# A change to a kernel

A Trainium2 kernel in Tile for eight cores. Each change is traced through the code before it is run; then its result is given, and at the end why.

## The inputs

From the reference program:

~~~python
kernel_name = 'mk_xattn_ffn_d1_seqx_r4_d55149'
~~~

The reference program's inputs, by name, type and shape, before any split over the cores:

~~~text
x: bfloat16 [16, 128, 512]
ctx_1024: bfloat16 [16, 128, 256]
fside_BxSx2_0: bfloat16 [16, 128, 2]
L0_xattn_Wq: bfloat16 [512, 512]
L0_xattn_Wkv: bfloat16 [256, 1024]
L0_xattn_Wout: bfloat16 [512, 512]
L0_xattn_bout: bfloat16 [512]
L0_ffn_gate_w: bfloat16 [16, 512]
L0_ffn_bias: bfloat16 [16]
L0_ffn_shared_w1: bfloat16 [352, 512]
L0_ffn_shared_w3: bfloat16 [352, 512]
L0_ffn_shared_w2: bfloat16 [512, 352]
L0_ffn_w1: bfloat16 [16, 352, 512]
L0_ffn_w3: bfloat16 [16, 352, 512]
L0_ffn_w2: bfloat16 [16, 512, 352]
~~~

## The kernel

This version passes the check below. Parts that the changes do not touch are left out, as marked.

~~~python
import math
import numpy as np
from concourse import bass, mybir
BF = mybir.dt.bfloat16
F32 = mybir.dt.float32
I32 = mybir.dt.int32
U32 = mybir.dt.uint32
ALU = mybir.AluOpType
ACT = mybir.ActivationFunctionType
AX = mybir.AxisListType
E_ = mybir.EngineType
NCORE = 8
H = 512
I = 352
E = 16
# ... lines 16 to 21 stand in the diff
    return {
        "x": (ax, None, None),
        "ctx_1024": (ax, None, None),
# ... lines 25 to 31 stand in the diff
    freq[1, :, 0] = -f
    freq[1, :, 1] = f
    k[:, 0:16] = freq.reshape(-1)
    k[:, 16:24] = math.pi / 2
    p = np.arange(128)
    k[:, 33] = (p // 16) % 2
    k[:, 32] = 1 - k[:, 33]
    k[:, 34] = p
# ... lines 40 to 45 stand in the diff
    out = outs[0]
    groups = [list(range(NCORE))]
    NU = SLOTS + 1
    NP = SLOTS // 2
    with (
        tc.sbuf_pool(name="const", bufs=1) as cp,
        tc.sbuf_pool(name="work", bufs=2) as wp,
        tc.sbuf_pool(name="wts", bufs=1) as rp,
        tc.psum_pool(name="pbig", bufs=3) as pbig,
        tc.psum_pool(name="pav", bufs=3) as pav,
        tc.psum_pool(name="pt", bufs=2) as pt,
    ):
        bias_bc = cp.tile([128, E], BF, name="bias_bc")
        nc.sync.dma_start(out=bias_bc[:], in_=ins["L0_ffn_bias"][:].unsqueeze(0).broadcast_to([128, E]))
        pos = cp.tile([128, NB, 2], BF, name="pos")
# ... lines 61 to 67 stand in the diff
        nc.scalar.dma_start(out=c_sb[:], in_=ins["ctx_1024"].rearrange("b p f -> p b f"))
        wkv = cp.tile([128, 2, 1024], BF, name="wkv")
        nc.sync.dma_start(out=wkv[:], in_=ins["L0_xattn_Wkv"].rearrange("(t p) n -> p t n", p=128))
        wq = cp.tile([128, 4, H], BF, name="wq")
        nc.scalar.dma_start(out=wq[:], in_=ins["L0_xattn_Wq"].rearrange("(t p) n -> p t n", p=128))
        pid = nc.sync.partition_id()
        zz = cp.tile([128, 512], BF, name="zz")
        nc.vector.memset(zz[:], 0.0)
        ident = cp.tile([128, 128], BF, name="ident")
        nc.gpsimd.memset(ident[:], 0.0)
        nc.gpsimd.affine_select(
            out=ident[:], in_=ident[:], pattern=[[-1, 128]], compare_op=ALU.not_equal, fill=1.0, base=0, channel_multiplier=1
        )
        ones = cp.tile([1, 128], BF, name="ones")
        nc.gpsimd.memset(ones[:], 1.0)
        onec = cp.tile([128, 1], BF, name="onec")
        nc.gpsimd.memset(onec[:], 1.0)
        iot = cp.tile([128, E], F32, name="iot")
        nc.gpsimd.iota(iot[:], pattern=[[1, E]], base=0, channel_multiplier=0, allow_small_or_imprecise_dtypes=True)
        def warm(n):
            for _ in range(n):
                w = pbig.tile([128, 512], F32, tag="big", name="warm")
# ... lines 90 to 94 left out
        with tc.manual_schedule(engines={E_.PE, E_.DVE, E_.Activation, E_.Pool}):
            bias_f = cp.tile([128, E], F32, name="bias_f")
            nc.vector.tensor_copy(bias_f[:], bias_bc[:])
            sbias = cp.tile([128, E], F32, name="sbias")
            sidx = cp.tile([128, E], U32, name="sidx")
            bias_r = cp.tile([128, E], F32, name="bias_r")
            nc.vector.max(sbias[:, 0:8], bias_f[:])
            nc.vector.max_index(sidx[:, 0:8], sbias[:, 0:8], bias_f[:])
            pos_f = cp.tile([128, NB, 2], F32, name="pos_f")
            nc.vector.tensor_copy(pos_f[:], pos[:])
            srec = rp.tile([128, NCORE, I + 192], BF, name="srec")
            prec = [rp.tile([128, NCORE, 2 * I + 384], BF, name=f"prec{q}") for q in range(NP)]
            def w13_ap(u, j, kt, o, n):
                if u == 0:
                    return srec[:, j * 4 + kt, o : o + n]
                q, hf = divmod(u - 1, 2)
                return prec[q][:, hf * 4 + kt, j * I + o : j * I + o + n]
            def w2_ap(u, it, n, h0, hn):
                if u == 0:
                    return srec[0:n, h0 // 64 : (h0 + hn) // 64, I + it * 64 : I + (it + 1) * 64]
                q, hf = divmod(u - 1, 2)
                o = 2 * I + it * 128
                return prec[q][0:n, hf * 4 + h0 // 128 : hf * 4 + (h0 + hn) // 128, o : o + 128]
            kcol = nc.sync.snap((pid % 4) * 128)
            half = nc.sync.snap(pid // 4)
            sn13 = rp.tile([88, 2, 4, 128], BF, name="sn13")
            sn2 = rp.tile([64, I], BF, name="sn2")
            for j, n in enumerate(("L0_ffn_shared_w1", "L0_ffn_shared_w3")):
                nc.sync.dma_start(out=sn13[:, j], in_=ins[n][:, bass.ds(kcol, 128)].rearrange("(j p) h -> p j h", p=88))
            nc.sync.dma_start(out=sn2[:], in_=ins["L0_ffn_shared_w2"][bass.ds(pid * 64, 64), :])
            pn = []
            for q in range(NP):
                e = nc.values_load(
                    sidx[0:1, bass.ds(half + 2 * q, 1)],
                    engines=[mybir.EngineType.SP],
                    min_val=0,
                    max_val=E - 1,
                    skip_runtime_bounds_check_because="index of a value within 16 biases",
                )
                n13 = rp.tile([88, 2, 4, 128], BF, name=f"pn13_{q}")
                n2 = rp.tile([128, I], BF, name=f"pn2_{q}")
                for j, n in enumerate(("L0_ffn_w1", "L0_ffn_w3")):
                    nc.sync.dma_start(
                        out=n13[:, j],
                        in_=ins[n][bass.ds(e, 1), :, bass.ds(kcol, 128)].rearrange("a (j p) h -> p (a j) h", p=88),
                    )
                nc.sync.dma_start(out=n2[:], in_=ins["L0_ffn_w2"][bass.ds(e, 1), bass.ds(kcol, 128), :].rearrange("a h i -> (a h) i"))
                pn.append((n13, n2))
            wout = cp.tile([128, 4, H], BF, name="wout")
            nc.sync.dma_start(out=wout[:], in_=ins["L0_xattn_Wout"].rearrange("(t p) n -> p t n", p=128))
            ssend = rp.tile([128, I + 192], BF, name="ssend")
            psend = [rp.tile([128, 2 * I + 384], BF, name=f"psend{q}") for q in range(NP)]
            nc.gpsimd.memset(ssend[96:128, I + 128 : I + 192], 0.0)
            for t in psend:
                nc.gpsimd.memset(t[96:128, 2 * I + 256 : 2 * I + 384], 0.0)
            pidp = nc.tensor.partition_id()
            hoff = nc.tensor.snap((pidp // 4) * 512)
            ang = cp.tile([128, NB, 2, 2, 4, 2], F32, name="ang")
            for d in range(2):
                nc.vector.tensor_mul(
                    ang[:, :, :, d].rearrange("p b t f c -> p b t (f c)"),
                    kc[:, 0:16].rearrange("p (t f) -> p t f", t=2).unsqueeze(1).broadcast_to([128, NB, 2, 8]),
                    pos_f[:, :, d : d + 1].unsqueeze(3).broadcast_to([128, NB, 2, 8]),
# ... lines 158 to 163 left out
            ki = cp.tile([128, 64], I32, name="ki")
            nc.vector.tensor_scalar(kf[:], angf, 1.0 / (2 * math.pi), None, ALU.mult)
# ... lines 166 to 169 left out
            sidx_f = cp.tile([128, E], F32, name="sidx_f")
            nc.vector.tensor_copy(sidx_f[:], sidx[:])
            red = cp.tile([128, 64], F32, name="red")
            nc.vector.scalar_tensor_tensor(red[:], kf[:], -2 * math.pi, angf, ALU.mult, ALU.add)
            perm = cp.tile([E, E], BF, name="perm")
            nc.vector.tensor_scalar(perm[:], sidx_f[0:E, :], iopf[0:E, :], None, ALU.is_equal)
            nc.vector.tensor_scalar(red[:], red[:], math.pi, -math.pi, ALU.min, ALU.max)
            tab = cp.tile([128, NB, 2, 16], BF, name="tab")
            nc.scalar.activation(tab[:].rearrange("p b t f -> p (b t f)"), red[:], ACT.Sin)
            nc.scalar.preload_act_table_set("exp_and_others")
            gate = cp.tile([E, H], BF, name="gate")
            nc.scalar.dma_start(out=gate[:], in_=ins["L0_ffn_gate_w"][:, :])
            bout = cp.tile([1, H], BF, name="bout")
            nc.scalar.dma_start(out=bout[:], in_=ins["L0_xattn_bout"][:].unsqueeze(0))
            mva = [cp.tile([128, 2], F32, name=f"mva{b}") for b in range(NB)]
            rsa = [cp.tile([128, 1], F32, name=f"rsa{b}") for b in range(NB)]
            def ln1_stats(b):
                st = wp.tile([128, 6], F32, tag="lnst", name="st")
                nc.vector.bn_stats(st[:], x_sb[:, b])
# ... lines 189 to 195 stand in the diff
                nc.gpsimd.tensor_copy(selm[:], ident[0:E, 0:E].unsqueeze(2).broadcast_to([E, E, 128]))
            selm = cp.tile([E, E, 128], BF, name="selm")
# ... lines 198 to 211 stand in the diff
            flag = cp.tile([1, 1], I32, name="flag")
            def tslot():
                return pt.tile([128, 512], BF, tag="t", name="pt")[:]
            cps, xps = {}, {}
            def c_pe(b):
                cps[b] = tslot()[:, 0:256].rearrange("p (t c) -> p t c", t=2)
                for t in range(2):
                    nc.tensor.transpose(cps[b][:, t, :], c_sb[:, b, t * 128 : (t + 1) * 128], ident[:])
            def c_dve(b):
                nc.vector.tensor_copy(cT[b][:], cps[b])
            def proj_k(b, nf=0):
                pk = pav.tile([128, H], F32, tag="a", name=f"pk{b}")
                fil(pk[:], nf)
                for t in range(2):
                    nc.tensor.matmul(pk[:], cT[b][:, t, :], wkv[:, t, 0:512], start=(t == 0), stop=(t == 1))
                nc.scalar.copy(raw[f"k{b}"][:], pk[:])
            def xn_dve(b):
                xps[b] = wp.tile([128, H], BF, tag="xn", name=f"xn{b}")
                nc.vector.tensor_scalar(xps[b][:], x_sb[:, b], mva[b][:, 0:1], rsa[b][:], ALU.subtract, ALU.mult)
            def x_pe(b):
                xn = xps[b]
                xps[b] = tslot().rearrange("p (t c) -> p t c", t=4)
                for t in range(4):
                    nc.tensor.transpose(xps[b][:, t, :], xn[:, t * 128 : (t + 1) * 128], ident[:])
            def x_dve(b):
                nc.vector.tensor_copy(xT[b][:], xps[b])
            def proj_q(b, nf=0):
                pq = pav.tile([128, H], F32, tag="a", name=f"pq{b}")
# ... lines 240 to 242 left out
                nc.scalar.copy(raw[f"q{b}"][:], pq[:])
            def front_v(b):
                pv = pav.tile([128, H], F32, tag="a", name=f"pv{b}")
                for t in range(2):
                    nc.tensor.matmul(pv[:], cT[b][:, t, :], wkv[:, t, 512:1024], start=(t == 0), stop=(t == 1))
                nc.scalar.copy(vaug[b][:, :, 0:16], pv[:].rearrange("p (h d) -> p h d", d=16))
            rots, pTs = {}, {}
            def rope_dve(nm, b, mid=None):
                r = raw[nm]
                m1 = wp.tile([128, H], BF, tag="m1", name=f"m1{nm}")
                m2 = wp.tile([128, NH, 8, 2], BF, tag="m2", name=f"m2{nm}")
                nc.vector.tensor_mul(
                    m1[:].rearrange("p (a c) -> p a c", c=16),
                    r[:].rearrange("p (a c) -> p a c", c=16),
                    tab[:, b, 0].unsqueeze(1).broadcast_to([128, NH, 16]),
# ... lines 258 to 260 left out
                for c in range(2):
                    nc.vector.tensor_mul(m2[:, :, :, c], rw[:, :, :, 1 - c], ts[:, :, c].unsqueeze(1).broadcast_to([128, NH, 8]))
                if mid:
                    mid()
                rots[nm] = rot = wp.tile([128, H], BF, tag="rot", name=f"rot{nm}")
                nc.vector.tensor_add(rot[:], m1[:], m2[:].rearrange("p a b c -> p (a b c)"))
            def rope_pe(nm):
                pTs[nm] = pT = tslot().rearrange("p (t c) -> p t c", t=4)
                for c in range(4):
                    nc.tensor.transpose(pT[:, c, :], rots[nm][:, c * 128 : (c + 1) * 128], ident[:])
            def k_even(b):
                nc.scalar.mul(kE[b][:], pTs[f"k{b}"], mask_e)
            def k_odd_act(b):
                nc.scalar.mul(kO[b][:], pTs[f"k{b}"], mask_o)
            def k_even_dve(b):
                nc.vector.tensor_scalar(kE[b][:], pTs[f"k{b}"], mask_e, None, ALU.mult)
            def k_odd(b):
                nc.vector.tensor_scalar(kO[b][:], pTs[f"k{b}"], mask_o, None, ALU.mult)
            def q_done(b):
                nc.vector.tensor_copy(qT[b][:], pTs[f"q{b}"])
            def gates():
                pg = tslot().bitcast(F32)[:, 0:64].rearrange("p (t c) -> p t c", t=4)
                for c in range(4):
                    nc.tensor.matmul(pg[:, c, :], gate[:, c * 128 : (c + 1) * 128], perm[:], start=True, stop=True)
                nc.vector.tensor_copy(gT[:], pg)
            shp = {}
            def shared_pe():
                shp[0] = wbf = pt.tile([128, 544], BF, tag="t", name="p13s")
                p13 = wbf[:, 0:352].rearrange("p (a b) -> p a b", a=4)
                flat = sn13[:].rearrange("p a j h -> p (a j h)")
                for j in range(4):
                    nc.tensor.transpose(p13[:, j, :], flat[:, bass.ds(hoff + j * 128, 128)], ident[0:88, 0:88])
                p2 = wbf[:, 352:544].rearrange("p (a b) -> p a b", a=3)
                for j, (o, n) in enumerate(ITILES):
                    nc.tensor.transpose(p2[0:n, j, :], sn2[:, o : o + n], ident[0:64, 0:64])
            def shared_send(cc):
                wbf = shp[0]
                nc.scalar.copy(ssend[:, 0 : I + 128], wbf[:, 0 : I + 128])
                nc.scalar.copy(ssend[0:96, I + 128 : I + 192], wbf[0:96, I + 128 : I + 192])
                inc = cc.remote_dma_broadcast_einops(srec[:], ssend[:], remote_sem=cc.sems[0], repeat="R p f -> S p R f")
                cc.wait_inc(cc.sems[0], inc, acquire=[srec[:]])
            p2s, p13s = {}, {}
            def pair_pe(q):
                n13, n2 = pn[q]
                p13s[q] = pt.tile([128, 704], BF, tag="t", name="p13")
                p13 = p13s[q][:].rearrange("p (a b c) -> p a b c", a=2, b=4)
                for a in range(2):
                    for j in range(4):
                        nc.tensor.transpose(p13[:, a, j, :], n13[:, a, j, :], ident[0:88, 0:88])
                p2s[q] = p2 = tslot()[:, 0:384].rearrange("p (a b) -> p a b", a=3)
                for j, (o, n) in enumerate(ITILES):
                    nc.tensor.transpose(p2[0:n, j, :], n2[:, o : o + n], ident[:])
            def pair_send(cc, q, cp13, cp2):
                d, p2 = psend[q], p2s[q]
                cp13(d[:, 0 : 2 * I], p13s[q][:])
                cp2(d[:, 2 * I : 2 * I + 256], p2[:, 0:2, :].rearrange("p a b -> p (a b)"))
                cp2(d[0:96, 2 * I + 256 : 2 * I + 384], p2[0:96, 2, :])
# ... lines 318 to 323 stand in the diff
                fil(lgs[0][:].rearrange("p a b c -> p (a b c)"), nf)
                for c2 in range(2):
                    c = cpair * 2 + c2
                    for par, kk in ((0, kE[b]), (1, kO[b])):
                        for t in range(2):
                            g = j % 2 * 2 + t
                            nc.tensor.matmul(
                                lgs[t][:, c2, par, :],
                                kk[32 * g : 32 * g + 32, c, :],
                                qT[b][32 * g : 32 * g + 32, c, :],
                                start=True,
                                stop=True,
                                tile_position=(32 * g, 0),
                            )
                for t in range(2):
                    exs[2 * j + t] = wp.tile([128, 2, 2, 128], BF, tag="ex", name="ex", bufs=6)
                    nc.scalar.activation(exs[2 * j + t][:], lgs[t][:], ACT.Exp, scale=0.25)
            def vpair(j):
                values(2 * j)
                values(2 * j + 1)
            def values(i):
                b, cpair, g = i // 8, i // 4 % 2, i % 4
                if g == 0:
                    avs[i // 4] = pav.tile([128, 16, 17], F32, tag="a", name=f"av{i // 4}")
                av = avs[i // 4]
                for c2 in range(2):
                    for par in range(2):
                        hl = c2 * 8 + g * 2 + par
                        nc.tensor.matmul(
                            av[:, hl, :], exs[i][:, c2, par, :], vaug[b][:, cpair * 16 + hl, :], start=True, stop=True
                        )
            def norm(b, cpair):
                av = avs[b * 2 + cpair]
                rec = recs[:, b * 2 + cpair, :]
                nc.vector.reciprocal(rec, av[:, :, 16])
                nc.vector.tensor_mul(
                    attn[b][:, cpair * 256 : (cpair + 1) * 256].rearrange("p (h d) -> p h d", d=16),
                    av[:, :, 0:16],
# ... lines 362 to 382 stand in the diff
                nc.vector.bn_stats(st[:], po[:])
# ... lines 384 to 407 stand in the diff
                rt = wp.tile([128, E], F32, tag="rt", name="rt")
                nc.vector.scalar_tensor_tensor(rt[:], sc[:], 0.5, sbias[:], ALU.mult, ALU.add)
                m8 = wp.tile([128, 8], F32, tag="m8", name="m8")
                i8 = wp.tile([128, 8], U32, tag="i8", name="i8")
                f8 = wp.tile([128, 2], F32, tag="f8", name="f8")
                nc.vector.max(m8[:], rt[:])
                nc.vector.max_index(i8[:], m8[:], rt[:])
                nc.vector.tensor_copy(f8[:], i8[:, 0:2])
                mk = wp.tile([128, E], F32, tag="mk", name="mk")
                nc.vector.tensor_scalar(mk[:], iot[:], f8[:, 0:1], None, ALU.is_equal)
                nc.vector.scalar_tensor_tensor(mk[:], iot[:], f8[:, 1:2], mk[:], ALU.is_equal, ALU.add)
                sel = wp.tile([128, E], F32, tag="sel", name="sel")
# ... lines 420 to 426 stand in the diff
                bad = wp.tile([128, 1], F32, tag="bad", name="bad")
                nc.vector.tensor_scalar(cl[:], rf, 1e-20, 1e15, ALU.max, ALU.min)
                nc.vector.scalar_tensor_tensor(cl[:], cl[:], 1.0, rf, ALU.mult, ALU.not_equal, accum_out=bad[:])
                nc.vector.tensor_copy(cbt[:, 1, E : E + 1], bad[:])
            def count_flag():
                pc = tslot().bitcast(F32)[0:1, 0 : E + 1]
                for b in range(NB):
                    nc.tensor.matmul(pc, onec[:], cbt[:, b, :], start=(b == 0), stop=(b == NB - 1))
                cnt = wp.tile([1, E + 1], F32, tag="cnt", name="cnt")
                nc.vector.scalar_tensor_tensor(cnt[:], pc, 0.0, kc[0:1, 52 : 52 + E + 1], ALU.not_equal, ALU.mult)
# ... lines 437 to 444 stand in the diff
            turn = [0]
            def up(u, b0, nb, between=None, defer=False):
# ... lines 447 to 457 stand in the diff
                    turn[0] ^= 1
                    if turn[0]:
                        pab = pbig.tile([128, 2, n_tok], F32, tag="big", name="pab")
                    else:
                        pab = pav.tile([128, 2, n_tok], F32, tag="a", name="pab")
                    for j in range(2):
                        for kt in range(4):
                            nc.tensor.matmul(
                                pab[0:n, j, :], w13_ap(u, j, kt, o, n), hTf[:, kt, tok], start=(kt == 0), stop=(kt == 3)
                            )
                    s = wp.tile([128, n_tok], BF, tag="s", name="s", bufs=4)
                    nc.scalar.activation(s[0:n], pab[0:n, 0, :], ACT.Silu)
                    def mults(s=s, n=n, it=it, pab=pab):
                        if u > 0:
                            nc.vector.tensor_mul(s[0:n], s[0:n], cw[0:n])
                        nc.vector.tensor_mul(
                            hh[u][0:n, it, b0 : b0 + nb, :].rearrange("p b t -> p (b t)"), s[0:n], pab[0:n, 1, :]
                        )
                    late.append(mults)
                    if not defer:
# ... lines 478 to 520 stand in the diff
                    ln2(b)
                    hn_dve(b)
                    x1_out(b)
# ... lines 524 to 531 stand in the diff
                    engines=[E_.SP],
                    min_val=0,
# ... lines 534 to 594 stand in the diff
                    f()
            with tc.collective(
                replica_groups=groups, shared_outs=[srec[:]] + [t[:] for t in prec], sems=NP + 1
            ) as cc:
                ln1_stats(0)
                c_pe(0)
                c_dve(0)
                c_pe(1)
                ln1_stats(1)
                xn_dve(0)
                c_dve(1)
                pool_setup()
                proj_k(0, 2)
                x_pe(0)
                proj_k(1, 2)
                x_dve(0)
                rope_dve("k0", 0)
                proj_q(0, 2)
                shared_pe()
# ... lines 614 to 638 left out
                norm(0, 0)
# ... lines 640 to 647 left out
                norm(0, 1)
                lpair(5)
                vpair(4)
                out_half(0, 1)
                lpair(6)
                pair_pe(1)
                pair_send(cc, 1, dve, dve)
                ln2(0)
                vpair(5)
                norm(1, 0)
                hn_dve(0)
                lpair(7)
                out_pre(1)
                out_half(1, 0)
                vpair(6)
                h_out(0)
                route(0)
                nc.scalar.preload_act_table(ACT.Silu)
                x1_out(0)
                pair_pe(2)
# ... lines 668 to 695 stand in the diff
            every = [cp.tile([128, NCORE, HC], BF, name=f"every{i}") for i in range(2 * NB)]
            outv = out.rearrange("(r b) p (c f) -> b c p r f", r=NCORE, b=NB, c=2)
            with tc.collective(replica_groups=groups, shared_outs=[t[:] for t in every], sems=2 * NB) as cc:
                for b in range(NB):
                    for u in range(NU - 2, NU):
                        up(u, b, 1)
                    for c in range(2):
                        i = b * 2 + c
                        y = pav.tile([128, HC], F32, tag="a", name=f"y{i}")
                        for u in range(NU):
                            for it, (o, n) in enumerate(ITILES):
                                nc.tensor.matmul(
                                    y[:],
                                    hh[u][0:n, it, b, :],
                                    w2_ap(u, it, n, c * HC, HC),
                                    start=(u == 0 and it == 0),
                                    stop=(u == NU - 1 and it == 2),
                                )
                        nc.vector.tensor_add(osb[i][:], y[:], x1[b][:, c * HC : (c + 1) * HC])
                        inc = cc.remote_dma_broadcast_einops(every[i][:], osb[i][:], remote_sem=cc.sems[i], repeat="R p f -> S p R f")
                        cc.wait_inc(cc.sems[i], inc, acquire=[every[i][:]])
            for b in range(NB):
                for c in range(2):
                    nc.sync.dma_start(out=outv[b, c], in_=every[b * 2 + c][:])
~~~

## The check

Each version is built for the chip and then run in the instruction-level simulator with its race detector on. The run must end, and the outputs must be finite and agree with the reference within bounds. A version can fail by a data race, a semaphore race, a deadlock, NaN or inf, wrong values, a read of memory that it has not written, or a refusal by the build. The simulator fills memory that was never written with NaN and refuses most reads of bytes that still belong to an earlier tile. Tile gives a tile its slot at its first write; tiles of one tag take their slots in the order in which the code first writes them, while other ready work may be reordered; a deadlock over slots is found when the kernel is built. The race detector takes semaphore waits and drains, with what follows from them, as order. Queue order serves between TensorE's matmuls and transposes, except in the row-tile case below; on another engine it does not order a compute instruction's write after an earlier compute instruction's read, whatever the distance. It also counts as data races, when nothing orders them, two engines on one PSUM bank and 32-partition quadrant, reads included; two matmuls from different row tiles of one tiling mode into one bank and quadrant; and two Pool instructions in which different Q7 cores both read or both write the same 16 partitions, the cores being counted from each operand's start partition. A wait on an engine's compute instruction covers its earlier compute instructions. Most reads of SBUF or PSUM bytes last written under another tensor's name are refused, padding included.

## Change 1, to the kernel above

~~~diff
--- before.py
+++ after.py
@@ -16,6 +16,7 @@
 NB = 2
 NH = 32
 SLOTS = 6
+EARLY = (1, 2)
 ITILES = [(0, 128), (128, 128), (256, 96)]
 def input_shard_spec():
     ax = ("core_a", "core_b", "hbm")
@@ -25,7 +26,7 @@
         "fside_BxSx2_0": (ax, None, None),
     }
 def _consts():
-    k = np.zeros((128, 69), np.float32)
+    k = np.zeros((128, 73), np.float32)
     f = 10000.0 ** (-np.arange(4) / 4.0)
     freq = np.zeros((2, 4, 2), np.float32)
     freq[0] = f[:, None]
@@ -40,6 +41,7 @@
     k[:, 35:37] = -0.5
     k[:, 52:68] = np.arange(16) + 1
     k[:, 68] = 64
+    k[p, 69 + p // 32] = 1
     return k
 def kernel(tc, ins, outs):
     nc = tc.nc
@@ -61,7 +63,7 @@
         nc.scalar.dma_start(out=pos[:], in_=ins["fside_BxSx2_0"].rearrange("b p d -> p b d"))
         x_sb = cp.tile([128, NB, H], BF, name="x_sb")
         nc.sync.dma_start(out=x_sb[:], in_=ins["x"].rearrange("b p f -> p b f"))
-        kc = cp.tile([128, 69], F32, name="kc")
+        kc = cp.tile([128, 73], F32, name="kc")
         nc.gpsimd.dma_start(out=kc[:], in_=nc.inline_tensor(_consts(), name="kconsts")[:, :])
         mask_e, mask_o, iopf, mhalf = (kc[:, 32:33], kc[:, 33:34], kc[:, 34:35], kc[:, 35:37])
         c_sb = cp.tile([128, NB, 256], BF, name="c_sb")
@@ -189,7 +191,8 @@
                 nc.vector.bn_aggr(mva[b][:], st[:])
                 nc.vector.tensor_scalar(rsa[b][:], mva[b][:, 1:2], 1e-5, None, ALU.add)
                 nc.gpsimd.tensor_tensor(rsa[b][:], rsa[b][:], mhalf[:, 0:1], ALU.pow)
-            vaug = [cp.tile([128, NH, 17], BF, name=f"v{b}") for b in range(NB)]
+            vall = cp.tile([128, NB * NH, 17], BF, name="vall")
+            vaug = [vall[:, b * NH : (b + 1) * NH, :] for b in range(NB)]
             def pool_setup():
                 for b in range(NB):
                     nc.gpsimd.memset(vaug[b][:, :, 16], 1.0)
@@ -198,14 +201,19 @@
             cT = [cp.tile([128, 2, 128], BF, name=f"cT{b}") for b in range(NB)]
             xT = [cp.tile([128, 4, 128], BF, name=f"xT{b}") for b in range(NB)]
             raw = {n: cp.tile([128, H], BF, name=f"raw{n}") for n in ("k0", "q0", "k1", "q1")}
-            qT = [cp.tile([128, 4, 128], BF, name=f"qt{b}") for b in range(NB)]
-            kE = [cp.tile([128, 4, 128], BF, name=f"ke{b}") for b in range(NB)]
-            kO = [cp.tile([128, 4, 128], BF, name=f"ko{b}") for b in range(NB)]
+            qTall = cp.tile([128, NB * 4, 128], BF, name="qt")
+            qT = [qTall[:, b * 4 : b * 4 + 4, :] for b in range(NB)]
+            kEall = cp.tile([128, NB * 4, 128], BF, name="ke")
+            kE = [kEall[:, b * 4 : b * 4 + 4, :] for b in range(NB)]
+            kOall = cp.tile([128, NB * 4, 128], BF, name="ko")
+            kO = [kOall[:, b * 4 : b * 4 + 4, :] for b in range(NB)]
             gT = cp.tile([128, 4, E], BF, name="gT")
-            x1 = [cp.tile([128, H], F32, name=f"x1_{b}") for b in range(NB)]
+            x1all = cp.tile([128, NB, H], F32, name="x1")
+            x1 = [x1all[:, b, :] for b in range(NB)]
             hT = cp.tile([128, 4, NB, 128], BF, name="hT")
             combT = cp.tile([E, NB, 128], BF, name="combT")
-            attn = [cp.tile([128, H], BF, name=f"attn{b}") for b in range(NB)]
+            attnall = cp.tile([128, NB * 4, 128], BF, name="attn")
+            attn = [attnall[:, b * 4 : b * 4 + 4, :].rearrange("p c f -> p (c f)") for b in range(NB)]
             recs = cp.tile([128, 2 * NB, 16], F32, name="recs")
             cbt = cp.tile([128, NB, E + 1], BF, name="cbt")
             nc.gpsimd.memset(cbt[:, :, E], 0.0)
@@ -318,6 +326,16 @@
                 inc = cc.remote_dma_broadcast_einops(prec[q][:], d[:], remote_sem=cc.sems[q + 1], repeat="R p f -> S p R f")
                 cc.wait_inc(cc.sems[q + 1], inc, acquire=[prec[q][:]])
             exs, avs, pos_ = {}, {}, {}
+            def key(b):
+                return b if isinstance(b, int) else "x"
+            def at(t, b):
+                if isinstance(b, int):
+                    return t[:, b]
+                return t[:, bass.ds(b, 1)].rearrange("p a f -> p (a f)")
+            def hT_at(b):
+                if isinstance(b, int):
+                    return hT[:, :, b, :]
+                return hT[:, :, bass.ds(b, 1), :].rearrange("p c a f -> p c (a f)")
             def lpair(j, nf=1):
                 b, cpair = j // 4, j // 2 % 2
                 lgs = [pbig.tile([128, 2, 2, 128], F32, tag="big", name="lg") for _ in range(2)]
@@ -362,21 +380,21 @@
                     rec.unsqueeze(2).broadcast_to([128, 16, 16]),
                 )
             def out_pre(b):
-                po = pav.tile([128, H], F32, tag="a", name=f"po{b}")
+                po = pav.tile([128, H], F32, tag="a", name=f"po{key(b)}")
                 nc.tensor.matmul(po[:], ones[:], bout[:], start=True, stop=False)
-                nc.tensor.matmul(po[:], ident[:], x_sb[:, b], start=False, stop=False)
-                pos_[b] = po
+                nc.tensor.matmul(po[:], ident[:], at(x_sb, b), start=False, stop=False)
+                pos_[key(b)] = po
             def out_half(b, h):
-                po = pos_[b]
+                po = pos_[key(b)]
                 pa = tslot()[:, 0:256].rearrange("p (t c) -> p t c", t=2)
                 for c in range(2):
-                    nc.tensor.transpose(pa[:, c, :], attn[b][:, (h * 2 + c) * 128 : (h * 2 + c + 1) * 128], ident[:])
+                    nc.tensor.transpose(pa[:, c, :], at(attnall, b * 4 + h * 2 + c), ident[:])
                 aT = wp.tile([128, 2, 128], BF, tag="aT", name="aT")
                 nc.vector.tensor_copy(aT[:], pa)
                 for c in range(2):
                     nc.tensor.matmul(po[:], aT[:, c, :], wout[:, h * 2 + c, :], start=False, stop=(h == 1 and c == 1))
             def ln2(b):
-                po = pos_[b]
+                po = pos_[key(b)]
                 st = wp.tile([128, 6], F32, tag="lnst", name="st")
                 mv = wp.tile([128, 2], F32, tag="lnmv", name="mv")
                 rs = wp.tile([128, 1], F32, tag="lnrs", name="rs")
@@ -384,24 +402,24 @@
                 nc.vector.bn_aggr(mv[:], st[:])
                 nc.vector.tensor_scalar(rs[:], mv[:, 1:2], 1e-5, None, ALU.add)
                 nc.gpsimd.tensor_tensor(rs[:], rs[:], mhalf[:, 0:1], ALU.pow)
-                lns[b] = (mv, rs)
+                lns[key(b)] = (mv, rs)
             lns, hns = {}, {}
             def hn_dve(b):
-                mv, rs = lns[b]
-                hns[b] = hn = wp.tile([128, H], BF, tag="hn", name="hn")
-                nc.vector.tensor_scalar(hn[:], pos_[b][:], mv[:, 0:1], rs[:], ALU.subtract, ALU.mult)
+                mv, rs = lns[key(b)]
+                hns[key(b)] = hn = wp.tile([128, H], BF, tag="hn", name="hn")
+                nc.vector.tensor_scalar(hn[:], pos_[key(b)][:], mv[:, 0:1], rs[:], ALU.subtract, ALU.mult)
             def x1_out(b):
-                nc.scalar.copy(x1[b][:], pos_[b][:])
+                nc.scalar.copy(at(x1all, b), pos_[key(b)][:])
             def h_out(b):
-                hn = hns[b]
+                hn = hns[key(b)]
                 ph = tslot().rearrange("p (t c) -> p t c", t=4)
                 for c in range(4):
                     nc.tensor.transpose(ph[:, c, :], hn[:, c * 128 : (c + 1) * 128], ident[:])
-                nc.vector.tensor_copy(hT[:, :, b, :], ph)
+                nc.vector.tensor_copy(hT_at(b), ph)
             def route(b):
                 pl = tslot().bitcast(F32)[:, 0:E]
                 for c in range(4):
-                    nc.tensor.matmul(pl, hT[:, c, b, :], gT[:, c, :], start=(c == 0), stop=(c == 3))
+                    nc.tensor.matmul(pl, hT_at(b)[:, c, :], gT[:, c, :], start=(c == 0), stop=(c == 3))
                 sc = wp.tile([128, E], F32, tag="sc", name="sc")
                 nc.scalar.activation(sc[:], pl, ACT.Tanh, scale=0.5)
                 nc.vector.tensor_scalar(sc[:], sc[:], 1.0, 1e-8, ALU.add, ALU.max)
@@ -420,7 +438,7 @@
                 ssum = wp.tile([128, 1], F32, tag="ssum", name="ssum")
                 nc.vector.scalar_tensor_tensor(sel[:], sc[:], 1.0, mk[:], ALU.mult, ALU.mult, accum_out=ssum[:])
                 nc.vector.reciprocal(ssum[:], ssum[:])
-                nc.vector.tensor_scalar(cbt[:, b, 0:E], sel[:], ssum[:], None, ALU.mult)
+                nc.vector.tensor_scalar(at(cbt, b)[:, 0:E], sel[:], ssum[:], None, ALU.mult)
             def usage_flag():
                 cl = wp.tile([128, 64], F32, tag="cl", name="cl")
                 rf = recs[:].rearrange("p a h -> p (a h)")
@@ -437,8 +455,8 @@
                 nc.vector.tensor_reduce(flag[:], cnt[:], AX.X, ALU.max)
             def route_b(b):
                 pcb = tslot()[0:E, 0:128]
-                nc.tensor.transpose(pcb, cbt[:, b, 0:E], ident[:])
-                nc.vector.tensor_copy(combT[:, b, :], pcb)
+                nc.tensor.transpose(pcb, at(cbt, b)[:, 0:E], ident[:])
+                nc.vector.tensor_copy(at(combT, b), pcb)
             hTf = hT[:].rearrange("p c b t -> p c (b t)")
             combf = combT[:].rearrange("p b t -> p (b t)")
             hh = [cp.tile([128, 3, NB, 128], BF, name=f"hh{u}") for u in range(NU)]
@@ -447,11 +465,15 @@
                 late = []
                 n_tok = nb * 128
                 tok = slice(b0 * 128, b0 * 128 + n_tok)
-                if u > 0:
+                cw = wp.tile([128, n_tok], BF, tag="cw", name="cw") if u > 0 else None
+                def weigh():
                     pcw = pt.tile([128, 256], F32, tag="t", name="pcw")[:, 0:n_tok]
                     nc.tensor.matmul(pcw, selm[:, u - 1, :], combf[:, tok], start=True, stop=True)
-                    cw = wp.tile([128, n_tok], BF, tag="cw", name="cw")
                     nc.scalar.copy(cw[:], pcw)
+                if u > 0 and defer:
+                    late.append(weigh)
+                elif u > 0:
+                    weigh()
                 for it, (o, n) in enumerate(ITILES):
                     if between and it in between:
                         between[it]()
@@ -478,43 +500,44 @@
                         late.pop()()
                 return late
             ENG = [E_.PE, E_.DVE, E_.Activation, E_.Pool, E_.SP]
-            def load_flag():
+            lim = cp.tile([1, 2], I32, name="lim")
+            keep = cp.tile([E, 1], F32, name="keep")
+            nc.gpsimd.memset(lim[:, 0:1], SLOTS)
+            nc.gpsimd.memset(keep[:], 1.0)
+            def load_reg(ap, top):
                 return nc.values_load(
-                    flag[:], engines=ENG, min_val=0, max_val=64, skip_runtime_bounds_check_because="a slot count or 64"
+                    ap, engines=ENG, min_val=0, max_val=top, skip_runtime_bounds_check_because="a slot count or 64"
                 )
-            def exact_attention(b):
-                for hf in range(2):
-                    av = pav.tile([128, 16, 17], F32, tag="a", name="xav")
-                    for hl in range(16):
-                        h = hf * 16 + hl
-                        c, g, par = h // 8, h % 8 // 2, h % 2
-                        lg = pbig.tile([128, 128], F32, tag="big", name="xlg")
-                        kk = (kE, kO)[par][b]
-                        nc.tensor.matmul(
-                            lg[:],
-                            qT[b][32 * g : 32 * g + 32, c, :],
-                            kk[32 * g : 32 * g + 32, c, :],
-                            start=True,
-                            stop=True,
-                            tile_position=(32 * g, 0),
-                        )
-                        mx = wp.tile([128, 1], F32, tag="xmx", name="xmx")
-                        nc.vector.tensor_reduce(mx[:], lg[:], AX.X, ALU.max)
-                        nc.vector.tensor_scalar(mx[:], mx[:], -0.25, None, ALU.mult)
-                        ex = wp.tile([128, 128], BF, tag="xex", name="xex")
-                        nc.scalar.activation(ex[:], lg[:], ACT.Exp, bias=mx[:], scale=0.25)
-                        pe = tslot()[:, 0:128]
-                        nc.tensor.transpose(pe, ex[:], ident[:])
-                        eT = wp.tile([128, 128], BF, tag="xeT", name="xeT")
-                        nc.vector.tensor_copy(eT[:], pe)
-                        nc.tensor.matmul(av[:, hl, :], eT[:], vaug[b][:, h, :], start=True, stop=True)
-                    avs[b * 2 + hf] = av
-                    norm(b, hf)
+            def exact_heads(bc):
+                av = pav.tile([128, 8, 17], F32, tag="a", name="xav")
+                for hl in range(8):
+                    g, kk = hl // 2, (kEall, kOall)[hl % 2]
+                    lg = pbig.tile([128, 128], F32, tag="big", name="xlg")
+                    kh = wp.tile([128, 128], BF, tag="xkh", name="xkh")
+                    nc.vector.tensor_scalar(kh[:], at(kk, bc), kc[:, 69 + g : 70 + g], None, ALU.mult)
+                    nc.tensor.matmul(lg[:], at(qTall, bc), kh[:], start=True, stop=True)
+                    mx = wp.tile([128, 1], F32, tag="xmx", name="xmx")
+                    nc.vector.tensor_reduce(mx[:], lg[:], AX.X, ALU.max)
+                    nc.vector.tensor_scalar(mx[:], mx[:], -0.25, None, ALU.mult)
+                    ex = wp.tile([128, 128], BF, tag="xex", name="xex")
+                    nc.scalar.activation(ex[:], lg[:], ACT.Exp, bias=mx[:], scale=0.25)
+                    pe = tslot()[:, 0:128]
+                    nc.tensor.transpose(pe, ex[:], ident[:])
+                    eT = wp.tile([128, 128], BF, tag="xeT", name="xeT")
+                    nc.vector.tensor_copy(eT[:], pe)
+                    nc.tensor.matmul(av[:, hl, :], eT[:], at(vall, bc * 8 + hl), start=True, stop=True)
+                rec = wp.tile([128, 8], F32, tag="xrec", name="xrec")
+                nc.vector.reciprocal(rec[:], av[:, :, 16])
+                nc.vector.tensor_mul(
+                    at(attnall, bc).rearrange("p (h d) -> p h d", d=16),
+                    av[:, :, 0:16],
+                    rec[:].unsqueeze(2).broadcast_to([128, 8, 16]),
+                )
             def exact_front():
-                for b in range(NB):
-                    exact_attention(b)
+                with tc.For_i(0, NB * 4) as bc:
+                    exact_heads(bc)
                 nc.scalar.preload_act_table(ACT.Silu)
-                for b in range(NB):
+                with tc.For_i(0, NB) as b:
                     out_pre(b)
                     out_half(b, 0)
                     out_half(b, 1)
@@ -524,8 +547,11 @@
                     h_out(b)
                     route(b)
                     route_b(b)
-                nc.vector.memset(cbt[:, 1, E : E + 1], 0.0)
-                count_flag()
+                for u in EARLY:
+                    nc.vector.memset(hh[u][:], 0.0)
+                nc.vector.memset(lim[:, 0:1], 0)
+                nc.vector.memset(flag[:], E)
+                nc.vector.memset(keep[:], 0.0)
             def extra_slot(s):
                 e = nc.values_load(
                     sidx[0:1, bass.ds(s, 1)],
@@ -534,61 +560,63 @@
                     max_val=E - 1,
                     skip_runtime_bounds_check_because="index of a value within 16 biases",
                 )
-                r13 = rp.tile([88, 2, 4, H], BF, name="r13")
+                r13 = rp.tile([88, 4, 2, H], BF, name="r13")
                 for j, nme in enumerate(("L0_ffn_w1", "L0_ffn_w3")):
                     nc.sync.dma_start(
-                        out=r13[:, j], in_=ins[nme][bass.ds(e, 1), :, :].rearrange("a (j p) h -> p (a j) h", p=88)
+                        out=r13[:, :, j], in_=ins[nme][bass.ds(e, 1), :, :].rearrange("a (j p) h -> p (a j) h", p=88)
                     )
-                r2 = rp.tile([128, 4, I], BF, name="r2")
-                nc.sync.dma_start(out=r2[:], in_=ins["L0_ffn_w2"][bass.ds(e, 1), :, :].rearrange("a (t p) i -> p (a t) i", p=128))
-                t13 = rp.tile([128, 4, 2, I], BF, name="t13")
-                for kt in range(4):
-                    for j in range(2):
-                        pw = tslot()[:, 0:352].rearrange("p (a b) -> p a b", a=4)
-                        for q in range(4):
-                            nc.tensor.transpose(pw[:, q, :], r13[:, j, q, kt * 128 : (kt + 1) * 128], ident[0:88, 0:88])
-                        nc.vector.tensor_copy(t13[:, kt, j, :].rearrange("p (a b) -> p a b", a=4), pw)
+                r2 = rp.tile([128, 4, 384], BF, name="r2")
+                nc.vector.memset(r2[:, :, I:384], 0.0)
+                nc.sync.dma_start(
+                    out=r2[:, :, 0:I], in_=ins["L0_ffn_w2"][bass.ds(e, 1), :, :].rearrange("a (t p) i -> p (a t) i", p=128)
+                )
+                t13 = rp.tile([128, 8, 384], BF, name="t13")
+                nc.vector.memset(t13[:, :, I:384], 0.0)
+                with tc.For_i(0, 8) as jk:
+                    pw = tslot()[:, 0:352].rearrange("p (a b) -> p a b", a=4)
+                    for q in range(4):
+                        flat = r13[:, q].rearrange("p j (k c) -> p (j k) c", c=128)
+                        nc.tensor.transpose(pw[:, q, :], at(flat, jk), ident[0:88, 0:88])
+                    nc.vector.tensor_copy(at(t13, jk)[:, 0:I].rearrange("p (a b) -> p a b", a=4), pw)
+                pcw = pt.tile([128, 256], F32, tag="t", name="xcw")
+                nc.tensor.matmul(pcw[:], at(selm, s), combf[:], start=True, stop=True)
+                xcw = rp.tile([128, 256], BF, name="xcws")
+                nc.scalar.copy(xcw[:], pcw[:])
                 t2 = rp.tile([128, 3, H], BF, name="t2")
-                for it, (o, n) in enumerate(ITILES):
+                hx = rp.tile([128, 3, 256], BF, name="hx")
+                with tc.For_i(0, 3) as it:
                     pw = tslot()
                     for q in range(4):
-                        nc.tensor.transpose(pw[0:n, q * 128 : (q + 1) * 128], r2[:, q, o : o + n], ident[:])
-                    nc.vector.tensor_copy(t2[0:n, it, :], pw[0:n])
-                pcw = pt.tile([128, 256], F32, tag="t", name="xcw")
-                nc.tensor.matmul(
-                    pcw[:], selm[:, bass.ds(s, 1), :].rearrange("p a b -> p (a b)"), combf[:], start=True, stop=True
-                )
-                cw = wp.tile([128, 256], BF, tag="cw", name="xcws")
-                nc.scalar.copy(cw[:], pcw[:])
-                hx = rp.tile([128, 3, 256], BF, name="hx")
-                for it, (o, n) in enumerate(ITILES):
+                        nc.tensor.transpose(pw[:, q * 128 : (q + 1) * 128], r2[:, q, bass.ds(it * 128, 128)], ident[:])
+                    nc.vector.tensor_copy(at(t2, it), pw)
                     pab = pbig.tile([128, 2, 256], F32, tag="big", name="xab")
                     for j in range(2):
                         for kt in range(4):
                             nc.tensor.matmul(
-                                pab[0:n, j, :], t13[:, kt, j, o : o + n], hTf[:, kt, :], start=(kt == 0), stop=(kt == 3)
+                                pab[:, j, :],
+                                t13[:, j * 4 + kt, bass.ds(it * 128, 128)],
+                                hTf[:, kt, :],
+                                start=(kt == 0),
+                                stop=(kt == 3),
                             )
                     sl = wp.tile([128, 256], BF, tag="s", name="xs", bufs=4)
-                    nc.scalar.activation(sl[0:n], pab[0:n, 0, :], ACT.Silu)
-                    nc.vector.tensor_mul(sl[0:n], sl[0:n], cw[0:n])
-                    nc.vector.tensor_mul(hx[0:n, it, :], sl[0:n], pab[0:n, 1, :])
-                for b in range(NB):
+                    nc.scalar.activation(sl[:], pab[:, 0, :], ACT.Silu)
+                    nc.vector.tensor_mul(sl[:], sl[:], xcw[:])
+                    nc.vector.tensor_mul(at(hx, it), sl[:], pab[:, 1, :])
+                with tc.For_i(0, NB) as b:
                     y = pav.tile([128, H], F32, tag="a", name="xy")
-                    for it, (o, n) in enumerate(ITILES):
-                        nc.tensor.matmul(
-                            y[:], hx[0:n, it, b * 128 : (b + 1) * 128], t2[0:n, it, :], start=(it == 0), stop=(it == 2)
-                        )
-                    nc.vector.tensor_add(x1[b][:], x1[b][:], y[:])
-            def rare_paths(redo):
-                used = load_flag()
-                with tc.If(used > SLOTS, preferred_fallthrough_block=False):
-                    with tc.If(used > E, preferred_fallthrough_block=False):
+                    for it in range(3):
+                        nc.tensor.matmul(y[:], hx[:, it, bass.ds(b * 128, 128)], t2[:, it, :], start=(it == 0), stop=(it == 2))
+                    nc.vector.tensor_add(at(x1all, b), at(x1all, b), y[:])
+            def rare_paths():
+                used = load_reg(flag[:], 64)
+                with tc.If(used > SLOTS, preferred_fallthrough_block=True):
+                    with tc.If(used > E):
                         exact_front()
-                        redo()
-                    used2 = load_flag()
-                    with tc.For_i(SLOTS, E) as s:
-                        with tc.If(used2 > s):
-                            extra_slot(s)
+                    first, last = load_reg(lim[:, 0:1], SLOTS), load_reg(flag[:], E)
+                    with tc.For_i(first, last) as s:
+                        extra_slot(s)
+                    nc.vector.tensor_scalar(combf[:], combf[:], keep[:], None, ALU.mult)
             act, dve = nc.scalar.copy, nc.vector.tensor_copy
             def run(fs):
                 for f in fs:
@@ -668,28 +696,23 @@
                 vpair(7)
                 norm(1, 1)
                 pair_send(cc, 2, dve, dve)
-                late = up(0, 0, 1, defer=True)
+                late = up(1, 0, 1, defer=True)
                 out_half(1, 1)
                 route_b(0)
                 run(late)
                 ln2(1)
                 hn_dve(1)
-                up(1, 0, 1)
+                up(2, 0, 1)
                 h_out(1)
                 route(1)
-                up(0, 1, 1)
+                usage_flag()
                 route_b(1)
                 up(1, 1, 1)
+                count_flag()
+                up(2, 1, 1)
                 x1_out(1)
-                usage_flag()
-            up(2, 0, 2)
-            count_flag()
-            up(3, 0, 2)
-            def redo():
-                for u in range(4):
-                    up(u, 0, 2)
-            rare_paths(redo)
-            for u in range(4, NU - 2):
+                rare_paths()
+            for u in [u for u in range(NU - 2) if u not in EARLY]:
                 up(u, 0, 2)
             HC = H // 2
             osb = [cp.tile([128, HC], BF, name=f"osb{i}") for i in range(2 * NB)]
~~~

### Trace

1. Hunks in order.
 - `EARLY = (1, 2)`.
 - The constants grow from 69 to 73 columns (`_consts`, `kc`), with `k[p, 69 + p // 32] = 1`.
 - The per-batch `vaug`, `qT`, `kE`, `kO`, `x1`, `attn` become slices of `vall`, `qTall`, `kEall`, `kOall`, `x1all`, `attnall`.
 - `key`, `at`, `hT_at` accept an int or a loop register, and the out/ln2/route functions use them.
 - `up` delays its weight matmul (`pcw` tag `t`, `cw` tag `cw`) through `weigh`.
 - `lim` and `keep` are new.
 - `exact_heads` replaces `exact_attention`; `exact_front` loops with `For_i`.
 - `extra_slot` is re-laid out with `r13`, `r2`, `t13`, `hx` padded to 384 channels.
 - `rare_paths` moves into the first collective, and the early slots become 1 and 2.

2. Constants. `p = np.arange(128)` precedes the new line. Columns are 69 + 0..3 = 69..72, inside width 73. `count_flag` reads `kc[0:1, 52:69]`, still 1..16 and 64. No overlap.

3. Merged tiles. `vall` is [128, 64, 17]; `vaug[1]` is rows 32..63, and `pool_setup` still writes column 16 of both halves while `front_v` writes 0:16. `qT[b]` is rows 4b..4b+3, of shape [128, 4, 128] as before. `attn[1]` is rows 4..7 flattened to 512, so `norm` for `cpair` 1 writes columns 256..511, which are rows 6 and 7. `out_half(1, 1)` reads `1*4 + 2 + c`, rows 6 and 7. Every consumer reads under the merged name, because the slices are views of it, so no byte changes owner.

4. Does the delayed weight reach `mults` in time? In `up(1, 0, 1, defer=True)`, `late` is [weigh, mults0, mults1, mults2], and `run` walks it forwards. `route_b(0)` is written before `run(late)`, so `combT[:, 0]` exists when `selm[:, 0]` multiplies `combf[:, 0:128]`. `weigh` writes `cw` before `mults0` reads it. In the undeferred case `weigh()` runs at once and `late` holds only mults.

5. Could the delay deadlock a tag? With `defer`, three `pab` tiles alternate between `big` (3 slots) and `a` (3 slots); at most two sit in `a` beside `po1`, which makes three. Three `s` tiles fit in 4. `pcw` is first written after `pa` and `pcb`, both of which are read by copies that precede it, so a slot of `t` (2) comes free. `cw` has two slots and is used one call at a time. The number of `up` steps before `h_out(1)` is six in both versions, so the `turn` parity is unchanged. No cycle forms.

6. Are the weights of slots 1 and 2 present? `w13_ap(1..2)` gives q = 0, so `prec[0]`, halves 0 and 1. Both depend on `pair_send(cc, 0, ...)`; its call stands in lines left out, but `pair_send(cc, 1, ...)` and `pair_send(cc, 2, ...)` are printed before this point, and the passing version's `up(1, 0, 1)` read the same `prec[0]` at the same place. `cc.wait_inc(... acquire=[prec[q][:]])` supplies the wait. `up(2, ...)` reads the other half of the same record, under the same acquire.

7. Coverage of `hh`. Slots 1 and 2 run for b = 0 and b = 1. `up(1, 1, 1)` stands after `h_out(1)` and `route_b(1)`, so its `hTf` and `combf` columns 128..255 are written. The later list is [0, 3, 4] with NB = 2, then 5 and 6 in the second collective. All seven of NU are written before `y` reads them.

8. `usage_flag` moves ahead of `route_b(1)`. It reads `recs`, written by `norm(1, 1)` earlier, and writes `cbt[:, 1, E]`. `count_flag` follows `route(0)`, `route(1)` and `usage_flag`, so all 17 columns of both blocks are set; column E of block 0 comes from the Pool memset. `flag` is written before `rare_paths` loads it.

9. Branch condition. Below or at 6 slots the If is skipped. Above 6 but at most 16, `first` = 6 from the Pool memset of `lim`, `last` = `flag`, so s runs 6..`flag`-1, at least one trip. `keep` is 1, leaving `combf` unchanged. With 64, `exact_front` sets `lim` = 0, `flag` = 16, `keep` = 0; then s runs 0..15, after which `combf` becomes zero and slots 3..6 yield zero. Slots 1 and 2 were cleared by `nc.vector.memset(hh[u][:], 0.0)`. Slot 0 needs no weight and is computed later from the new `hT`. The sum is each expert once.

10. `exact_heads`. For bc = 0, 5, 7: at 5 (b 1, c 1), head row `5*8 + hl` = 40..47, which is 32 + 8..15; at 7, rows 56..63, the last. `kh` masks the 32-row group g and `kE`/`kO` already mask the 16-row parity, so a K = 128 product gives one head. `xav` is 8*17*4 = 544 bytes, one bank. No row tiles remain in it. DVE's pointer scalar from `kc` is an fp32 [128, 1] operand, which the Trainium skill permits at its own dtype.

11. `extra_slot`. `r13[:, q]` is [88, 2, 512], viewed as 8 rows of 128 with uniform stride, so jk = j*4 + kt. `t13[:, j*4+kt, ...]` reads the same order. For it = 2, columns 256..383: 352..383 are memset zero in both `r2` and `t13`. So transposes fill all 128 rows of `pw`, `t2` is whole, and `hx` rows 96..127 of the last block are zero times zero. No unwritten byte is read. `xcw` sits in `rp`, outside the inner loop's rotating tags. Each matmul output is 512 fp32 columns or fewer; `pab` is 2*256*4 = 2048 bytes, one bank as the skill's PSUM limit asks.

12. Dynamic indices only step free dimensions, never partitions, which is the rule of the Trainium skill for operands. A register-held slice was already used for `selm` as stationary and `sn13` in transposes. Space grows by roughly 2 KiB; large tiles sum far below 208 KiB.

13. Does the If inside the collective break an order? It touches none of `srec`, `prec`, `ssend`, `psend`, nor `cc.sems`; the collective's increments are issued before it, with the same waits. `up(0, 0, 2)` reads `srec` after the collective ends. Whether the builder restricts control flow there is not shown, and the Trainium skill does not say.

14. Weighing. No printed line gives a certain fault. The riskiest new access is the deferred `cw` read in slot 1, closed by `late.append(weigh)` standing first in `late` and `run(late)` following `route_b(0)`. A residual doubt is register-bounded loops and branches inside the collective. The forecast is that the version passes.

Verdict before the run: it passes the check (chance of passing: 72 in 100).

### Result

The version passed the check.

## Why change 1 passed

A near version read memory that it had not written, or went out of bounds:

~~~text
concourse.bass_interp.WorkerFailure: Worker process crashed during simulation: 2 (exit code 1), 3 (exit code 1), 4 (exit code 1), 5 (exit code 1), 6 (exit code 1), 7 (exit code 1)
Worker 2 raised RuntimeError: Attempt to read data for sbuf tensor combT_263 (id: 69) accessed memory that's uninitialized
(The other workers' errors are in this exception's `raised`, and on stderr.)
~~~

From that version to this one:

~~~diff
--- before.py
+++ after.py
@@ -466,9 +466,13 @@
                 n_tok = nb * 128
                 tok = slice(b0 * 128, b0 * 128 + n_tok)
-                if u > 0:
+                cw = wp.tile([128, n_tok], BF, tag="cw", name="cw") if u > 0 else None
+                def weigh():
                     pcw = pt.tile([128, 256], F32, tag="t", name="pcw")[:, 0:n_tok]
                     nc.tensor.matmul(pcw, selm[:, u - 1, :], combf[:, tok], start=True, stop=True)
-                    cw = wp.tile([128, n_tok], BF, tag="cw", name="cw")
                     nc.scalar.copy(cw[:], pcw)
+                if u > 0 and defer:
+                    late.append(weigh)
+                elif u > 0:
+                    weigh()
                 for it, (o, n) in enumerate(ITILES):
                     if between and it in between:
~~~

The place that could most easily break is slot 1's routing weight. The early call is now `up(1, 0, 1, defer=True)`, written before `route_b(0)`. Its weight matmul multiplies `selm[:, u - 1, :]` by `combf[:, tok]`, a view of `combT`, and columns 0 to 127 of that are first written in `route_b(0)` by `nc.vector.tensor_copy(at(combT, b), pcb)`.

The line that keeps it right is `late.append(weigh)`. `weigh` becomes the first entry of `late`, and `run(late)` follows `route_b(0)`, so `pcw` and then `cw` are produced before the first of `mults` reads `cw`. Calls without `defer` weigh at once, and each of those printed stands after the `route_b` for its batch.

The near version lacked this. With `if u > 0:` the matmul was issued inside `up`, ahead of `route_b(0)`, and the simulator stopped on `combT_263` "accessed memory that's uninitialized". The message names the tensor but not the instruction; the two versions differ only in when this matmul and its copy are issued, so this matmul is the reader.

The starting kernel was protected because its deferred call was `up(0, 0, 1, defer=True)`, where slot 0 has no weight. The deciding rule, that a read must come after the write in code order, follows from the code and the check; the message confirms it.

On a chip. No chip run of this version is shown, and a pass in the simulator leaves that open.

The trace in hindsight. The forecast was right, and step 4 decided it: `late` is weigh followed by three mults, run after `route_b(0)`.

Step 6 is false in "read the same `prec[0]` at the same place". In the starting kernel `up(1, 0, 1)` stood after `hn_dve(1)`; the first read of slot 1 is now earlier, before `out_half(1, 1)`. What orders it is the `acquire=[prec[q][:]]` wait, which the step also gives. The call of `pair_send` for pair 0 is in left-out lines.

The pass settles step 13's doubt: the builder takes `If` and `For_i` inside the collective. It does not show that the inputs entered the rare branch, so steps 9 to 11 are not shown by a run.

Two smaller statements are also wrong. Step 1 says that `r13` and `hx` are padded to 384 channels: only `r2` and `t13` gain the padding, `r13` only swaps two dimensions, and `hx` keeps its shape. Step 12's "far below 208 KiB" does not hold either: with every name or tag taking its own slots, the printed tiles come to roughly 200 KiB per partition.

To carry over. When a different slot is put into a deferred early call, check which extra inputs that slot reads at issue, here the weights in `combT`, and whether those reads are deferred past their writer as well.
